# Destination-row fetch reworked from one 256-row window per tile to one 640-row window per edge group, with the plan, pick masks, turning matmuls and window ring to match

A Trainium2 kernel in raw Bass, reviewed for correctness before it was run.

## The reference

~~~python
import numpy as np
import jax
import jax.numpy as jnp
def _softmax(x, axis=-1):
    return jax.nn.softmax(x, axis=axis)
def _gelu(x):
    return jax.nn.gelu(x, approximate=True)
def _silu(x):
    return jax.nn.silu(x)
def _sigmoid(x):
    return jax.nn.sigmoid(x)
def _layernorm(x, axis=-1, eps=1e-05):
    m = jnp.mean(x, axis=axis, keepdims=True)
    v = jnp.var(x, axis=axis, keepdims=True)
    return (x - m) / jnp.sqrt(v + eps)
def _scatter_add(tgt, idx, src, axis=0):
    return tgt.at[idx].add(src)
def _segment_sum(src, seg, n):
    return jax.ops.segment_sum(src, seg, n)
kernel_name = 'mk_gnn_resnorm_d1_gnn_r32_52b116'
def setup_inputs(seed: int=0):
    np.random.seed(seed)
    _w = jnp.asarray
    def _rec_inputs():
        import jax
        import jax.numpy as jnp
        _gk = jax.random.key(seed)
        x = -0.000202 + 1 * jax.random.normal(jax.random.fold_in(_gk, 1), (50000, 128), jnp.float32)
        src = jax.random.randint(jax.random.fold_in(_gk, 2), (50000,), 0, 50000, jnp.int32)
        dst = jax.random.randint(jax.random.fold_in(_gk, 3), (50000,), 0, 50000, jnp.int32)
        _o = jnp.argsort(dst, stable=True)
        src = src[_o]
        dst = dst[_o]
        edge_attr_16 = 0.000254156 + 0.999948 * jax.random.normal(jax.random.fold_in(_gk, 11), (50000, 16), jnp.float32)
        return (x, src, dst, edge_attr_16)
    x, src, dst, edge_attr_16 = _rec_inputs()
    def _L0_gnn_setup():
        import jax, jax.numpy as jnp
        import numpy as np
        N = 50000
        E = 25000
        D = 128
        DE = 16
        key = jax.random.key(seed)
        ks = jax.random.split(key, 12)
        def lin(k, fan_in, fan_out):
            bound = 1.0 / np.sqrt(fan_in)
            kw, kb = jax.random.split(k)
            W = jax.random.uniform(kw, (fan_in, fan_out), jnp.float32, -bound, bound)
            b = jax.random.uniform(kb, (fan_out,), jnp.float32, -bound, bound)
            return (W, b)
        x = jax.random.normal(ks[0], (N, D), jnp.float32)
        edge_index = jax.random.randint(ks[1], (2, E), 0, N, jnp.int64)
        edge_attr = jax.random.normal(ks[2], (E, DE), jnp.float32)
        eW1, eb1 = lin(ks[3], 2 * D + DE, D)
        eW2, eb2 = lin(ks[4], D, D)
        nW1, nb1 = lin(ks[5], 2 * D, D)
        nW2, nb2 = lin(ks[6], D, D)
        return {'x': x, 'edge_index': edge_index, 'edge_attr': edge_attr, 'eW1': eW1, 'eb1': eb1, 'eW2': eW2, 'eb2': eb2, 'nW1': nW1, 'nb1': nb1, 'nW2': nW2, 'nb2': nb2}
    _L0_gnn_all = _L0_gnn_setup()
    _L0_gnn_in = {k: v for k, v in _L0_gnn_all.items() if k in ('eW1', 'eb1', 'eW2', 'eb2', 'nW1', 'nb1', 'nW2', 'nb2')}
    del _L0_gnn_all
    return {'x': x, 'src': src, 'dst': dst, 'edge_attr_16': edge_attr_16, 'L0_gnn_eW1': _L0_gnn_in['eW1'], 'L0_gnn_eb1': _L0_gnn_in['eb1'], 'L0_gnn_eW2': _L0_gnn_in['eW2'], 'L0_gnn_eb2': _L0_gnn_in['eb2'], 'L0_gnn_nW1': _L0_gnn_in['nW1'], 'L0_gnn_nb1': _L0_gnn_in['nb1'], 'L0_gnn_nW2': _L0_gnn_in['nW2'], 'L0_gnn_nb2': _L0_gnn_in['nb2']}
def reference(x, src, dst, edge_attr_16, L0_gnn_eW1, L0_gnn_eb1, L0_gnn_eW2, L0_gnn_eb2, L0_gnn_nW1, L0_gnn_nb1, L0_gnn_nW2, L0_gnn_nb2):
    import jax
    import jax.numpy as jnp
    def _L0_gnn_ref(x, edge_index, edge_attr, eW1, eb1, eW2, eb2, nW1, nb1, nW2, nb2):
        import jax, jax.numpy as jnp
        import numpy as np
        N = 50000
        E = 25000
        D = 128
        DE = 16
        row, col = (edge_index[0], edge_index[1])
        edge_input = jnp.concatenate([x[row], x[col], edge_attr], axis=-1)
        h = jax.nn.silu(edge_input @ eW1 + eb1)
        m_ij = jax.nn.silu(h @ eW2 + eb2)
        agg = jax.ops.segment_sum(m_ij, row, num_segments=x.shape[0])
        node_input = jnp.concatenate([x, agg], axis=-1)
        update = jax.nn.silu(node_input @ nW1 + nb1) @ nW2 + nb2
        return x + update
    edge_index = jnp.stack([src, dst])
    x = _layernorm(x + _L0_gnn_ref(x, edge_index, edge_attr_16, L0_gnn_eW1, L0_gnn_eb1, L0_gnn_eW2, L0_gnn_eb2, L0_gnn_nW1, L0_gnn_nb1, L0_gnn_nW2, L0_gnn_nb2), axis=-1)
    return x
_drawn_inputs = setup_inputs
def setup_inputs(seed=0):
    import zlib
    import numpy as np
    out = dict(_drawn_inputs(seed))
    spreads = {}
    factors = {'edge_attr_16': 8.0,
     'L0_gnn_eW1': 8.0,
     'L0_gnn_eb1': 23.045,
     'L0_gnn_eW2': 7.953,
     'L0_gnn_eb2': 54.405,
     'L0_gnn_nb1': 8.0,
     'L0_gnn_nb2': 3.605}
    for name, (base, spread) in spreads.items():
        noise = np.random.default_rng([zlib.crc32(name.encode()), seed]).standard_normal(out[name].shape)
        drawn = base * np.exp(spread * noise) if base else spread * noise
        out[name] = jnp.asarray(drawn.astype(out[name].dtype))
    for name, factor in factors.items():
        out[name] = (out[name] * factor).astype(out[name].dtype)
    return out
~~~

## The kernel before

This version passed the check below.

Parts that the change does not touch are left out, as marked.

~~~python
from contextlib import ExitStack
import concourse.bass as bass
from concourse import mybir
P = 128
D = 128
TILES = 4
GROUP = TILES * P
WINDOW = 2 * P
EPS = 1e-5
BUCKET = 80
SLOTS = P
BUCKETS_IN_BLOCK = 8
NODE_ROWS = BUCKET * BUCKETS_IN_BLOCK // P
BLOCK = P * NODE_ROWS
BLOCK_ROWS = SLOTS * BUCKETS_IN_BLOCK
HALF = BLOCK // 2
ROW = D + 4
FINE = 5
BANK = 512
CHUNK = 14
PAUSES = 11, 20
F32 = mybir.dt.float32
F16 = mybir.dt.float16
BF16 = mybir.dt.bfloat16
I32 = mybir.dt.int32
ALU = mybir.AluOpType
ACT = mybir.ActivationFunctionType
AX = mybir.AxisListType
X_SRC = 26
WINDOWS = 3
ROWS_IN = 3
ATTR = 3
Q = 8
LEAD, SHORT = X_SRC + 2, 6
LATE, LATE_X = 3 * X_SRC, 9
SLOTS_IN = 4
X_FROM, X_OVER = 8, 70
HOLD = 14
OWN = 8
SELF_FROM = 14
SELF = 2
Y = 4
ACT_ROWS = 3
FILL = 8
ADDED_TILES = 31
def padded_edges(E):
    return (E + GROUP - 1) // GROUP * GROUP
def gnn_kernel(nc, E, x, xT, src_all, src_idx, dst_idx, dst_g, attrT, w1s, w1d, w1a, eb1, w2, eb2, nw1a, nb1, nw1b, nw2, nb2,
               out):
    N = x.shape[0]
    DE = attrT.shape[0]
    GROUPS = dst_g.shape[0]
    COLS = GROUPS * TILES
    BUCKETS = N // BUCKET
    BLOCKS = N // BLOCK
    LAST_P = N - BLOCKS * BLOCK
    NODE_BLOCKS = BLOCKS + 1
    STORED = NODE_BLOCKS - HOLD
    PADS = GROUPS * GROUP - E
    EDGE_TILES = (E + P - 1) // P
    TABLE_BLOCKS = (BLOCK * NODE_BLOCKS // BUCKET + PADS + BUCKETS_IN_BLOCK - 1) // BUCKETS_IN_BLOCK
    COARSES = BUCKETS // FINE
    BANK_COLS = COLS // 4
    ALL = COLS + GROUP
    SPLIT = BANK
    assert BUCKETS * BUCKET == N and LAST_P == BUCKET and COARSES * FINE == BUCKETS and COARSES <= P
    assert SELF_FROM + NODE_BLOCKS < GROUPS and LATE < SELF_FROM + STORED and SELF_FROM > X_SRC - LEAD + 4
    assert BANK_COLS * 4 == COLS and BANK_COLS * FINE <= BANK and COLS % CHUNK == 0 and GROUPS <= P
    table = nc.dram_tensor("table", (TABLE_BLOCKS * BLOCK_ROWS, ROW), F32, kind="Internal").ap()
    edges_dram = nc.dram_tensor("edges_dram", (GROUPS, 3 * GROUP), F16, kind="Internal").ap()
    own_dram = nc.dram_tensor("own_dram", (1, 3 * GROUP), F16, kind="Internal").ap()
    first_dram = nc.dram_tensor("first_dram", (GROUPS, TILES), I32, kind="Internal").ap()
    rows_dram = nc.dram_tensor("rows_dram", (P, COLS), I32, kind="Internal").ap()
    u0_dram = nc.dram_tensor("u0_dram", (STORED, P, BLOCK), F32, kind="Internal").ap()
    q_dram = nc.dram_tensor("q_dram", (P, D), F32, kind="Internal").ap()
    with ExitStack() as ctx:
        def sb(name, shape, dt=F32):
            return ctx.enter_context(nc.sbuf_tensor(name, shape, dt))
        def sem(name):
            return ctx.enter_context(nc.semaphore(name))
        psum = [ctx.enter_context(nc.psum_tensor(f"psum{i}", [P, 2 * SPLIT], F32)) for i in range(4)]
# ... lines 82 to 88 left out
        w_attr = sb("w_attr", [DE, D])
        b_e1, b_e2, b_n1 = sb("b_e1", [P, 1]), sb("b_e2", [P, 1]), sb("b_n1", [P, 1])
        b_n2, b_parts, ones_bf = sb("b_n2", [P, D]), sb("b_parts", [P, D], BF16), sb("ones_bf", [P, P], BF16)
        ident = sb("ident", [P, P])
        earlier = sb("earlier", [P, P], F16)
        minus_half = sb("minus_half", [P, NODE_ROWS])
        row_f, part_f = sb("row_f", [P, 2]), sb("part_f", [P, 1])
        local_ids = sb("local_ids", [P, BUCKET])
        first_row = sb("first_row", [1, COLS], I32)
        idx_src, idx_dst = sb("idx_src", [P, COLS], I32), sb("idx_dst", [P, COLS], I32)
        bucket, local, base_row = sb("bucket", [P, ALL]), sb("local", [P, COLS]), sb("base_row", [P, COLS])
        in_tile, own_rows = sb("in_tile", [P, COLS]), sb("own_rows", [P, COLS], I32)
        pos = sb("pos", [P, COLS], I32)
        is_fine = sb("is_fine", [P, COLS, FINE], F16)
        before_tile = sb("before_tile", [P, FINE, COLS + 1], F16)
        ring = sb("ring", [P, X_SRC * TILES * D])
        x_src = [ring[:, s * TILES * D:(s + 1) * TILES * D] for s in range(X_SRC)]
        windows = sb("windows", [P, WINDOWS * TILES * 2 * D])
        window = [windows[:, s * TILES * 2 * D:(s + 1) * TILES * 2 * D].rearrange("p (t c) -> p t c", t=TILES)
                  for s in range(WINDOWS)]
        edge_rows = sb("edge_rows", [P, ROWS_IN * 3 * GROUP], F16)
        edges = [edge_rows[:, s * 3 * GROUP:(s + 1) * 3 * GROUP] for s in range(ROWS_IN)]
        work = sb("work", [P, 12 * GROUP])
        pick = [work[:, s * 2 * GROUP:(s + 1) * 2 * GROUP].rearrange("p (r e) -> p r e", r=2) for s in range(2)]
        xsT, xdT, hT, mT = ([work[:, (4 + 2 * k + s) * GROUP:(5 + 2 * k + s) * GROUP] for s in range(2)] for k in range(4))
        attr = [sb(f"attr{s}", [DE, GROUP]) for s in range(ATTR)]
        is_coarseT = [sb(f"is_coarseT{s}", [P, GROUP], F16) for s in range(2)]
        same = sb("same", [P, TILES, P], F16)
        hit, look = sb("hit", [P, TILES, FINE]), sb("look", [P, TILES])
        qs = sb("qs", [P, Q * TILES * ROW])
# ... lines 119 to 121 left out
        with ExitStack() as plan:
            def tmp(name, shape, dt=F32):
                return plan.enter_context(nc.sbuf_tensor(name, shape, dt))
# ... lines 125 to 130 left out
            whole_i, whole, part, low = (tmp("whole_i", [P, ALL], I32), tmp("whole", [P, ALL]), tmp("part", [P, ALL]),
                                         tmp("low", [P, ALL]))
            coarse, fine = tmp("coarse", [P, ALL]), tmp("fine", [P, COLS], F16)
            own_homes = tmp("own_homes", [P, 2 * CHUNK * COARSES], F16)
            sums = tmp("sums", [P, FINE, COLS + 1])
            dst_i = tmp("dst_i", [GROUPS, TILES, P], I32)
            dst_min, dst_max, dst_first = (tmp(n, [GROUPS, TILES]) for n in ("dst_min", "dst_max", "dst_first"))
            first_i = tmp("first_i", [GROUPS, TILES], I32)
            reach, fullest = tmp("reach", [GROUPS, TILES]), tmp("fullest", [P, 1])
            worst, worst_all, fits = tmp("worst", [P, 1]), tmp("worst_all", [1, 1]), tmp("fits", [1, 1])
            b_high, b_mid = tmp("b_high", [P, D], BF16), tmp("b_mid", [P, D], BF16)
            edges_b = tmp("edges_b", [GROUPS, 3, GROUP], F16)
        own_b = before_tile[0:1, :, :].rearrange("p f c -> p (f c)")[:, 0:3 * GROUP].rearrange("p (a e) -> p a e", a=3)
        is_coarse = []
        for tile, bytes_in in ((work[:, :].bitcast(F16), 48 * GROUP), (qs[:, :].bitcast(F16), Q * TILES * ROW * 4),
                               (windows[:, :].bitcast(F16), WINDOWS * TILES * 2 * D * 4), (edge_rows, ROWS_IN * 6 * GROUP),
                               (own_homes, 4 * CHUNK * COARSES)):
            for k in range(bytes_in // (2 * CHUNK * COARSES)):
                is_coarse.append(tile[:, k * CHUNK * COARSES:(k + 1) * CHUNK * COARSES].rearrange("p (c f) -> p c f", f=COARSES))
        HOMES = len(is_coarse)
        own_x = [sb(f"own_x{s}", [P, BLOCK])[:, :] for s in range(OWN)]
        own_u0 = [sb(f"own_u0{s}", [P, BLOCK])[:, :] for s in range(OWN)]
        xT_in = [sb(f"xT_in{s}", [P, BLOCK]) for s in range(SELF)]
        u0_out = [sb(f"u0_out{s}", [P, BLOCK]) for s in range(SELF)]
        def carve(tile, at, count, size):
            return [tile[:, at + s * size:at + (s + 1) * size] for s in range(count)], at + count * size
        slots_in, at = carve(ring, 0, SLOTS_IN, BUCKETS_IN_BLOCK * ROW)
# ... lines 158 to 170 left out
        shift, at = carve(windows, at, Y, NODE_ROWS)
        minus_mean, at = carve(windows, at, Y, NODE_ROWS)
        stats = [a.rearrange("p (r s) -> p r s", r=NODE_ROWS) for a in stats]
        moments = [a.rearrange("p (r s) -> p r s", r=NODE_ROWS) for a in moments]
        s_idx_src, s_idx_dst, s_src_i, s_dst_i, s_weights = (
            sem(n) for n in ("s_idx_src", "s_idx_dst", "s_src_i", "s_dst_i", "s_weights"))
        s_slot_i, s_iota, s_consts, s_ident, s_empty, s_fill = (
            sem(n) for n in ("s_slot_i", "s_iota", "s_consts", "s_ident", "s_empty", "s_fill"))
        s_plan, s_ids, s_is_fine, s_is_coarse, s_count_mm, s_sums, s_before_tile, s_worst, s_fit_mm, s_fits_i = (
            sem(n) for n in ("s_plan", "s_ids", "s_is_fine", "s_is_coarse", "s_count_mm", "s_sums", "s_before_tile",
                             "s_worst", "s_fit_mm", "s_fits_i"))
        s_first, s_edges_b, s_plan_out, s_first_row, s_own_rows, s_q_tail = (
            sem(n) for n in ("s_first", "s_edges_b", "s_plan_out", "s_first_row", "s_own_rows", "s_q_tail"))
        s_rows_out, s_row1, s_q_out, s_window_clear = (
            sem(n) for n in ("s_rows_out", "s_row1", "s_q_out", "s_window_clear"))
# ... lines 186 to 209 left out
        WEIGHT_LOADS = 11
        FILL_BLOCKS = [(b, min(FILL, NODE_BLOCKS - b)) for b in range(0, NODE_BLOCKS, FILL)]
# ... lines 212 to 283 left out
        def _(sp):
            sp.dma_start(idx_src[:], src_idx).then_inc(s_idx_src, 16)
            sp.dma_start(src_i[:], src_all).then_inc(s_src_i, 16)
            sp.dma_start(dst_i[:], dst_g.rearrange("g (t p) -> g t p", p=P)).then_inc(s_dst_i, 16)
            for dst_sb, src_dram in ((w_src, w1s), (w_dst, w1d), (w_attr, w1a), (w_e2, w2), (w_agg, nw1b), (w_self, nw1a),
                                     (w_out, nw2)):
                sp.dma_start(dst_sb[:], src_dram).then_inc(s_weights, 16)
            for dst_sb, src_dram in ((b_e1, eb1), (b_e2, eb2), (b_n1, nb1)):
                sp.dma_start(dst_sb[:], src_dram.rearrange("(p a) -> p a", a=1)).then_inc(s_weights, 16)
            sp.dma_start(b_n2[:], nb2.partition_broadcast(P)).then_inc(s_weights, 16)
            sp.dma_start(idx_dst[:], dst_idx).then_inc(s_idx_dst, 16)
            def load_attr(g):
                if g >= GROUPS:
                    return
                wait(sp, s_h_mm, g - ATTR + 1)
                sp.dma_start(attr[g % ATTR][:], attrT[:, g * GROUP:(g + 1) * GROUP]).then_inc(s_attr[g % ATTR], 16)
            def load_edges(rows, g):
                if g >= GROUPS:
                    return
                wait(sp, s_in_tile_row, g - ROWS_IN + 1)
                sp.dma_start(edges[g % ROWS_IN], rows.partition_broadcast(P)).then_inc(s_edges[g % ROWS_IN], 16)
            for g in range(ATTR):
                load_attr(g)
            sp.wait_ge(s_first, 1)
            sp.dma_start(first_dram, first_i[:]).then_inc(s_plan_out, 16)
            sp.wait_ge(s_edges_b, 2)
            sp.dma_start(edges_dram, edges_b[:].rearrange("g a e -> g (a e)")).then_inc(s_plan_out, 16)
            sp.dma_start(own_dram, own_b.rearrange("g a e -> g (a e)")).then_inc(s_plan_out, 16)
            sp.wait_ge(s_plan_out, 48)
            sp.dma_start(first_row[:], first_dram.rearrange("(a g) t -> a (g t)", a=1)).then_inc(s_first_row, 16)
            sp.wait_ge(s_first_row, 16)
            sp.wait_ge(s_fits_i, 1)
            fit = sp.value_load(fits_i[0:1, 0:1], min_val=0, max_val=1)
            def load_windows(g):
                if g >= GROUPS:
                    return
                wait(sp, s_dst_turned, g - WINDOWS + 1)
                for t in range(TILES):
                    at = sp.value_load(first_row[0:1, g * TILES + t:g * TILES + t + 1], min_val=0, max_val=N - WINDOW)
                    sp.dma_start(window[g % WINDOWS][:, t, :], x[bass.ds(at, WINDOW), :].rearrange("(p r) d -> p (r d)", p=P)
                                 ).then_inc(s_window[g % WINDOWS], 16)
            def pass_on_gathered(g):
                if g >= GROUPS:
                    return
                wait(sp, s_dst_gathered[g % WINDOWS], (g // WINDOWS + 1) * (16 * TILES))
                sp.sem_inc(s_window[g % WINDOWS], 16 * TILES)
            def serve_self(g):
                i = g - SELF_FROM + 1
                if 0 <= i - 2 < STORED:
                    store_u0(i - 2)
                if i == 0:
                    sp.wait_ge(s_fill, 16 * len(FILL_BLOCKS))
                    sp.wait_ge(s_ident, 1)
                    sp.wait_ge(s_iota, 2)
                    sp.wait_ge(s_pos, 1)
                if 0 <= i < NODE_BLOCKS:
                    b = self_block(i)
                    wait(sp, s_self_mm, halves_before(i - SELF + 1))
                    n = halves(b)[-1].stop
                    sp.dma_start(xT_in[i % SELF][:, 0:n], xT[b][:, 0:n]).then_inc(s_xT_in[i % SELF], 16)
                if STORED <= i < NODE_BLOCKS:
                    b = self_block(i)
                    sp.wait_ge(s_src_turned, LATE)
                    sp.dma_start(x_in[b], rows_of(x, b)).then_inc(s_xu_in[b], 16)
            def store_u0(i):
                n = halves(self_block(i))[-1].stop
                sp.wait_ge(s_u0, halves_before(i + 1))
                sp.dma_start(u0_dram[i][:, 0:n], u0_out[i % SELF][:, 0:n]).then_inc(s_u0_out[i % SELF], 16)
            with sp.If_eq(sp.to_reg(fit), 1):
                for g in range(-3, GROUPS):
                    load_edges(edges_dram[min(g + 3, GROUPS - 1)], g + 3)
                    load_windows(g + 3)
                    if g >= 0:
                        load_attr(g + 3)
                    serve_self(g)
            with sp.Else():
                for g in range(-3, GROUPS):
                    load_edges(own_dram[0], g + 3)
                    serve_self(g)
                    pass_on_gathered(g + 3)
                    if g >= 0:
                        load_attr(g + 3)
            sp.wait_ge(s_src_turned, GROUPS)
            def load_x(b):
                p, r, _ = node_shape(b)
                wait(sp, s_y, b - HOLD + 1)
# ... lines 370 to 386 left out
                    load_u0(c)
            for s in range(3):
                sp.wait_ge(s_out[s], 16 * ((NODE_BLOCKS - s + 2) // 3))
        @block.gpsimd
        def _(pool):
            pool.iota(slot_i[:], [[0, BUCKETS_IN_BLOCK]], base=0, channel_multiplier=1).then_inc(s_slot_i, 1)
            pool.iota(row_i[:], [[1, 2]], base=0, channel_multiplier=2).then_inc(s_iota, 1)
            pool.iota(own_b.rearrange("a k e -> a (k e)"), [[0, 3 * TILES], [2, P]], base=0, channel_multiplier=0,
                      allow_small_or_imprecise_dtypes=True).then_inc(s_edges_b, 1)
            pool.iota(bucket_i[:], [[1, COARSES]], base=0, channel_multiplier=0).then_inc(s_iota, 1)
            def gather(rows, idx, g, t, done):
                pool.indirect_dma_start(
                    rows, None, x[:, :], bass.IndirectOffsetOnAxis(ap=idx[:, g * TILES + t:g * TILES + t + 1], axis=0)
                ).then_inc(done, 16)
# ... lines 401 to 405 left out
                    gather(x_src[x_slot(g)][:, t * D:(t + 1) * D], idx_src, g, t, s_gathered[pair(g)])
            def gather_dst(g):
                if g >= GROUPS:
                    return
                wait(pool, s_dst_turned, g - WINDOWS + 1)
                for t in range(TILES):
                    gather(window[g % WINDOWS][:, t, 0:D], idx_dst, g, t, s_dst_gathered[g % WINDOWS])
            pool.memset(ones[:], 1.0).then_inc(s_consts, 1)
            pool.memset(minus_half[:], -0.5).then_inc(s_consts, 1)
            pool.wait_ge(s_consts, 2)
            pool.affine_select(out=ident[:], in_=ones[:], compare_op=ALU.is_equal, fill=0.0, base=0,
                               pattern=[[-1, P]], channel_multiplier=1).then_inc(s_ident, 1)
            pool.affine_select(out=earlier_f[:], in_=ones[:], compare_op=ALU.is_gt, fill=0.0, base=0,
                               pattern=[[-1, P]], channel_multiplier=1).then_inc(s_consts, 1)
            pool.wait_ge(s_idx_src, 16)
            for g in range(X_SRC):
                if g == PAUSES[0]:
                    pool.wait_ge(s_count_mm, COLS // CHUNK - HOMES)
                if g == PAUSES[1]:
                    pool.wait_ge(s_count_mm, COLS // CHUNK)
                gather_src(g)
            pool.wait_ge(s_fits_i, 1)
# ... lines 428 to 436 left out
            def add_rows(g):
                wait(pool, s_q, 2 * (g + 1))
                for t in range(tiles_of(g)):
                    c = g * TILES + t
                    pool.dma_start(row1[0:1, :], rows_dram[:, c:c + 1].rearrange("p a -> a p"),
                                   allow_slow_non_contiguous=True).then_inc(s_row1, 16)
                    pool.dma_start(q_dram, q[g % Q][:, t, 0:D]).then_inc(s_q_out, 16)
                    pool.wait_ge(s_row1, 16 * (c + 1))
# ... lines 445 to 476 left out
            def node_rstd(b):
# ... lines 478 to 489 left out
                pool.tensor_tensor(shift[b % Y][0:p, 0:r], minus_mean[b % Y][0:p, 0:r], rstd[b % Y][0:p, 0:r],
                                   ALU.mult).then_inc(s_shift, 1)
            def scale_rest(b):
                p, r, _ = node_shape(b)
# ... lines 494 to 505 left out
        def _(pe):
            pe.wait_ge(s_is_fine, 1)
            for c in range(COLS):
                if c % CHUNK == 0:
                    pe.wait_ge(s_is_coarse, c // CHUNK + 1)
                o = c % BANK_COLS * FINE
                last = nc.tensor.matmul(p_count[c // BANK_COLS][0:COARSES, o:o + FINE], is_coarse[c // CHUNK % HOMES][:, c % CHUNK, :],
                                        is_fine[:, c, :], start=True, stop=True)
                if c % CHUNK == CHUNK - 1:
                    last.then_inc(s_count_mm, 1)
            pe.wait_ge(s_ident, 1)
            pe.wait_ge(s_worst, 1)
            nc.tensor.matmul(p_fit, worst[:], ident[:], start=True, stop=True).then_inc(s_fit_mm, 1)
            pe.wait_ge(s_weights, 16 * WEIGHT_LOADS)
            def turn_src(g):
                if g >= GROUPS:
                    return
                wait(pe, s_gathered[pair(g)], pair_gathered(g))
                wait(pe, s_xsT, g)
                for t in range(TILES):
                    last = nc.tensor.transpose(p_src[:, t * P:(t + 1) * P], x_src[x_slot(g)][:, t * D:(t + 1) * D], ident[:])
                last.then_inc(s_src_turned, 1)
            def turn_dst(g):
                if g >= GROUPS:
                    return
                wait(pe, s_window[g % WINDOWS], 16 * TILES * (g // WINDOWS + 1))
                wait(pe, s_pick, g + 1)
                wait(pe, s_xdT, g)
                for t in range(TILES):
                    for r in range(2):
                        last = nc.tensor.matmul(p_dst[:, t * P:(t + 1) * P], window[g % WINDOWS][:, t, r * D:(r + 1) * D],
                                                pick[g % 2][:, r, t * P:(t + 1) * P], start=r == 0, stop=r == 1)
                last.then_inc(s_dst_turned, 1)
            def look_up(g):
                if g >= GROUPS:
                    return
                wait(pe, s_is_coarseT, g + 1)
                wait(pe, s_pos, g)
                for t in range(TILES):
                    last = nc.tensor.matmul(p_look[:, t * FINE:(t + 1) * FINE], is_coarseT[g % 2][0:COARSES, t * P:(t + 1) * P],
                                            before_tile[0:COARSES, :, g * TILES + t], start=True, stop=True)
                last.then_inc(s_look_mm, 1)
            def self_mm(g, a):
                i = g - SELF_FROM
                if not 0 <= i < NODE_BLOCKS or a >= len(halves(self_block(i))):
                    return
                wait(pe, s_xT_in[i % SELF], loads_in(SELF, i))
                wait(pe, s_u0, halves_before(i) + a)
                cols = halves(self_block(i))[a]
                nc.tensor.matmul(p_self[:, 0:cols.stop - cols.start], w_self[:], xT_in[i % SELF][:, cols], start=True, stop=True
                                 ).then_inc(s_self_mm, 1)
            def q_mm(g):
                wait(pe, s_mT, g + 1)
                wait(pe, s_q, 2 * (g - 1))
                for t in range(TILES):
                    last = nc.tensor.matmul(p_q[g % 2][:, t * D:(t + 1) * D], mT[g % 2][:, t * P:(t + 1) * P], w_agg[:],
                                            start=True, stop=True)
                last.then_inc(s_q_mm, 1)
            pe.wait_ge(s_before_tile, 1)
            turn_src(0)
            turn_dst(0)
            look_up(0)
            for g in range(GROUPS):
                wait(pe, s_attr[g % ATTR], 16 * (g // ATTR + 1))
                wait(pe, s_hT, g)
                nc.tensor.matmul(p_h, w_attr[:], attr[g % ATTR][:], start=True, stop=False)
                wait(pe, s_xsT, g + 1)
                nc.tensor.matmul(p_h, w_src[:], xsT[g % 2], start=False, stop=False)
                wait(pe, s_xdT, g + 1)
                nc.tensor.matmul(p_h, w_dst[:], xdT[g % 2], start=False, stop=True).then_inc(s_h_mm, 1)
                turn_dst(g + 1)
                self_mm(g, 0)
# ... lines 578 to 687 left out
        def _(dve):
            V = nc.vector
            V.memset(empty[:], 0.0).then_inc(s_empty, 1)
            dve.wait_ge(s_slot_i, 1)
            dve.wait_ge(s_empty, 1)
            V.tensor_copy(empty[:].rearrange("p (b c) -> p b c", c=ROW)[:, :, D], slot_i[:]).then_inc(s_empty, 1)
            V.memset(worst[:], 0.0).then_inc(s_plan, 1)
            def floor_div(of, by, steps):
                V.tensor_scalar(whole_i[:], of[:], 1.0 / by, 0.25 / by, ALU.mult, ALU.add).then_inc(s_plan, 1)
                dve.wait_ge(s_plan, steps + 1)
                V.tensor_copy(whole[:], whole_i[:]).then_inc(s_plan, 1)
# ... lines 699 to 701 left out
                dve.wait_ge(s_plan, steps + 3)
                V.tensor_scalar(low[:], part[:], 0.0, None, ALU.is_lt).then_inc(s_plan, 1)
                dve.wait_ge(s_plan, steps + 4)
            def quotient(out):
                V.tensor_tensor(out, whole[:], low[:], ALU.subtract).then_inc(s_plan, 1)
            dve.wait_ge(s_src_i, 16)
            V.tensor_copy(src_f[:], src_i[:]).then_inc(s_plan, 1)
# ... lines 709 to 711 left out
            V.scalar_tensor_tensor(out=local[:], in0=low[:, 0:COLS], scalar=float(BUCKET), in1=part[:, 0:COLS], op0=ALU.mult,
                                   op1=ALU.add).then_inc(s_plan, 1)
            dve.wait_ge(s_plan, 8)
            floor_div(bucket, FINE, 8)
            quotient(coarse[:])
            V.scalar_tensor_tensor(out=fine[:], in0=low[:, 0:COLS], scalar=float(FINE), in1=part[:, 0:COLS], op0=ALU.mult,
                                   op1=ALU.add).then_inc(s_plan, 1)
            dve.wait_ge(s_plan, 14)
            for v in range(FINE):
                last = V.tensor_scalar(is_fine[:, :, v], fine[:], float(v), None, ALU.is_equal)
            last.then_inc(s_is_fine, 1)
            dve.wait_ge(s_dst_i, 16)
            V.tensor_reduce(dst_min[:], dst_i[:], AX.X, ALU.min)
            V.tensor_reduce(dst_max[:], dst_i[:], AX.X, ALU.max).then_inc(s_plan, 1)
            dve.wait_ge(s_plan, 15)
            V.tensor_scalar(dst_first[:], dst_min[:], float(N - WINDOW), None, ALU.min).then_inc(s_plan, 1)
            dve.wait_ge(s_plan, 16)
            V.tensor_copy(first_i[:], dst_first[:]).then_inc(s_first, 1)
            V.tensor_copy(edges_b[:, 1, :], coarse[0:GROUPS, COLS:ALL])
            V.tensor_copy(edges_b[:, 2, :], bucket[0:GROUPS, COLS:ALL])
            V.tensor_tensor(edges_b[:, 0, :].rearrange("g (t p) -> g t p", p=P), dst_i[:],
                            dst_first[:].unsqueeze(2).to_broadcast([GROUPS, TILES, P]), ALU.subtract).then_inc(s_edges_b, 1)
            dve.wait_ge(s_iota, 2)
            V.tensor_copy(coarse_ids[:], bucket_i[:]).then_inc(s_plan, 1)
            dve.wait_ge(s_plan, 17)
            for c in range(COLS):
                if c % CHUNK == 0 and c >= HOMES * CHUNK:
                    dve.wait_ge(s_count_mm, c // CHUNK - HOMES + 1)
                last = V.tensor_scalar(is_coarse[c // CHUNK % HOMES][:, c % CHUNK, :], coarse_ids[:], coarse[:, c:c + 1], None,
                                       ALU.is_equal)
                if c % CHUNK == CHUNK - 1:
                    last.then_inc(s_is_coarse, 1)
            V.tensor_tensor(reach[:], dst_max[:], dst_first[:], ALU.subtract).then_inc(s_plan, 1)
            V.tensor_copy(row_f[:], row_i[:])
            V.tensor_copy(part_f[:], slot_i[:, 0:1])
            V.tensor_copy(local_ids[:].rearrange("p (r n) -> p r n", r=NODE_ROWS),
                          bucket_i[:, 0:BUCKET].rearrange("p (n r) -> p r n", r=NODE_ROWS))
            dve.wait_ge(s_plan, 18)
            V.tensor_reduce(worst[0:GROUPS, :], reach[:], AX.X, ALU.max).then_inc(s_plan, 1)
            V.memset(sums[:, :, 0:1], 0.0)
            dve.wait_ge(s_consts, 3)
            V.tensor_copy(earlier[:], earlier_f[:]).then_inc(s_ids, 1)
            for k in range(4):
                cols = slice(1 + k * BANK_COLS, 1 + (k + 1) * BANK_COLS)
                dve.wait_ge(s_count_mm, ((k + 1) * BANK_COLS + CHUNK - 1) // CHUNK)
                for v in range(FINE):
# ... lines 758 to 760 left out
                    V.tensor_tensor_scan(out=sums[0:COARSES, v, cols], data0=ones[0:COARSES, 0:BANK_COLS], data1=counts,
                                         initial=sums[0:COARSES, v, cols.start - 1:cols.start] if k > 0 else 0.0,
                                         op0=ALU.mult, op1=ALU.add).then_inc(s_sums, 1)
            dve.wait_ge(s_sums, 4 * FINE)
            V.tensor_reduce(fullest[0:COARSES, :], sums[0:COARSES, :, COLS], AX.X, ALU.max).then_inc(s_plan, 1)
            dve.wait_ge(s_plan, 20)
            V.scalar_tensor_tensor(out=worst[0:COARSES, :], in0=fullest[0:COARSES, :], scalar=(WINDOW - 1) / SLOTS,
                                   in1=worst[0:COARSES, :], op0=ALU.mult, op1=ALU.max).then_inc(s_worst, 1)
            dve.wait_ge(s_plan_out, 48)
            V.tensor_copy(before_tile[0:COARSES, :, :], sums[0:COARSES, :, :]).then_inc(s_before_tile, 1)
            for s in range(Q):
                V.memset(q[s][:, :, D:ROW], 0.0).then_inc(s_q_tail, 1)
            dve.wait_ge(s_fit_mm, 1)
            V.tensor_reduce(worst_all[:], p_fit, AX.X, ALU.max).then_inc(s_plan, 1)
            dve.wait_ge(s_plan, 21)
            V.tensor_scalar(fits[:], worst_all[:], float(WINDOW - 1), None, ALU.is_le).then_inc(s_plan, 1)
            dve.wait_ge(s_plan, 22)
            V.tensor_copy(fits_i[:], fits[:]).then_inc(s_fits_i, 1)
            floor_div(bucket, BUCKETS_IN_BLOCK, 22)
            V.tensor_tensor(src_f[:], whole[:], low[:], ALU.subtract).then_inc(s_plan, 1)
            V.scalar_tensor_tensor(out=base_row[:], in0=low[:, 0:COLS], scalar=float(BUCKETS_IN_BLOCK), in1=part[:, 0:COLS],
                                   op0=ALU.mult, op1=ALU.add).then_inc(s_plan, 1)
            dve.wait_ge(s_plan, 28)
            V.scalar_tensor_tensor(out=base_row[:], in0=src_f[:, 0:COLS], scalar=float(BLOCK_ROWS), in1=base_row[:],
                                   op0=ALU.mult, op1=ALU.add).then_inc(s_plan, 1)
            dve.wait_ge(s_plan, 29)
            V.scalar_tensor_tensor(out=own_rows[:], in0=local[:], scalar=float(BUCKETS_IN_BLOCK), in1=base_row[:],
                                   op0=ALU.mult, op1=ALU.add).then_inc(s_own_rows, 1)
            dve.wait_ge(s_weights, 16 * WEIGHT_LOADS)
            dve.wait_ge(s_own_rows, 1)
# ... lines 791 to 794 left out
            dve.wait_ge(s_b_parts, 2)
            V.tensor_tensor(b_left, b_n2[:], b_high[:], ALU.subtract).then_inc(s_b_parts, 1)
            dve.wait_ge(s_b_parts, 3)
            V.tensor_copy(b_mid[:], b_left).then_inc(s_b_parts, 1)
            V.tensor_scalar(b_sum, b_high[:], ident[:, 0:1], None, ALU.mult).then_inc(s_b_parts, 1)
            dve.wait_ge(s_b_parts, 5)
            V.tensor_tensor(b_low, b_left, b_mid[:], ALU.subtract).then_inc(s_b_parts, 1)
            V.scalar_tensor_tensor(out=b_sum, in0=b_mid[:], scalar=ident[:, 1:2], in1=b_sum, op0=ALU.mult, op1=ALU.add
                                   ).then_inc(s_b_parts, 1)
# ... lines 804 to 814 left out
            def compare_edges(g):
                if g >= GROUPS:
                    return
                wait(dve, s_edges[g % ROWS_IN], 16 * (g // ROWS_IN + 1))
                wait(dve, s_dst_turned, g - 1)
                places, coarses, buckets = (edges[g % ROWS_IN][:, k * GROUP:(k + 1) * GROUP] for k in range(3))
                for r in range(2):
                    last = V.tensor_scalar(pick[g % 2][:, r, :], places, row_f[:, r:r + 1], None, ALU.is_equal)
                last.then_inc(s_pick, 1)
                wait(dve, s_look_mm, g - 1)
                V.tensor_scalar(is_coarseT[g % 2][:], coarses, part_f[:, 0:1], None, ALU.is_equal).then_inc(s_is_coarseT, 1)
                for t in range(TILES):
                    c = g * TILES + t
                    last = V.scalar_tensor_tensor(out=same[:, t, :], in0=buckets[:, t * P:(t + 1) * P], scalar=bucket[:, c:c + 1],
                                                  in1=earlier[:], op0=ALU.is_equal, op1=ALU.mult, accum_out=in_tile[:, c:c + 1])
                last.then_inc(s_in_tile, 1)
                dve.wait_ge(s_in_tile, g + 1)
                cols = slice(g * TILES, (g + 1) * TILES)
                V.scalar_tensor_tensor(out=base_row[:, cols], in0=in_tile[:, cols], scalar=float(BUCKETS_IN_BLOCK),
                                       in1=base_row[:, cols], op0=ALU.mult, op1=ALU.add).then_inc(s_in_tile_row, 1)
            def find_pos(g):
                if g >= GROUPS:
# ... lines 837 to 841 left out
                dve.wait_ge(s_hit, g + 1)
                V.tensor_reduce(look[:], hit[:], AX.X, ALU.add).then_inc(s_look, 1)
                dve.wait_ge(s_look, g + 1)
                dve.wait_ge(s_in_tile_row, g + 1)
                V.scalar_tensor_tensor(out=pos[:, cols], in0=look[:], scalar=float(BUCKETS_IN_BLOCK), in1=base_row[:, cols],
                                       op0=ALU.mult, op1=ALU.add).then_inc(s_pos, 1)
            def copy_q(g):
                wait(dve, s_scattered[g % Q], 16 * tiles_before(g, Q))
# ... lines 850 to 892 left out
def kernel(**inputs):
# ... lines 894 to 898 left out
    N, E = x.shape[0], src.shape[0]
    pads = padded_edges(E) - E
    def by_partition(idx):
        return idx.reshape(-1, P).T
    def by_group(idx):
        rows = idx.reshape(-1, GROUP)
        return np.concatenate([rows, np.zeros((P - len(rows), GROUP), idx.dtype)])
    def by_block(x):
        blocks, last = N // BLOCK, N % BLOCK
        rows = np.zeros((blocks + 1, D, BLOCK), x.dtype)
# ... lines 909 to 911 left out
        return rows
    no_node = ((-(-N // BLOCK) * BLOCK) + BUCKET * np.arange(pads)).astype(src.dtype)
    dst_padded = np.concatenate([dst, np.full(pads, N - 1, dst.dtype)])
    src_padded = np.concatenate([src, no_node])
    eW1, nW1 = a["L0_gnn_eW1"], a["L0_gnn_nW1"]
    arrays = {
        "x_d": x, "xT_d": by_block(x),
        "src_all_d": np.concatenate([by_partition(src_padded), by_group(src_padded)], axis=1),
        "src_idx_d": by_partition(np.concatenate([src, np.zeros(pads, src.dtype)])),
        "dst_idx_d": by_partition(dst_padded), "dst_g_d": dst_padded.reshape(-1, GROUP),
        "attrT_d": np.concatenate([attr.T, np.zeros((attr.shape[1], pads), attr.dtype)], axis=1),
        "w1s_d": eW1[:D], "w1d_d": eW1[D:2 * D], "w1a_d": eW1[2 * D:], "eb1_d": a["L0_gnn_eb1"],
        "w2_d": a["L0_gnn_eW2"], "eb2_d": a["L0_gnn_eb2"],
        "nw1a_d": nW1[:D], "nb1_d": a["L0_gnn_nb1"], "nw1b_d": nW1[D:],
        "nw2_d": a["L0_gnn_nW2"], "nb2_d": a["L0_gnn_nb2"],
    }
    arrays = {k: np.ascontiguousarray(v) for k, v in arrays.items()}
    nc = bacc.Bacc("TRN2", target_bir_lowering=False, num_devices=1)
    args = [nc.dram_tensor(k, v.shape, mybir.dt.from_np(v.dtype), kind="ExternalInput").ap() for k, v in arrays.items()]
    out = nc.dram_tensor("out", (N, D), F32, kind="ExternalOutput").ap()
# ... lines 932 to 935 left out
~~~

## The change

Edges are sorted by destination, so the four tiles of a group need nearly consecutive rows of x. The change replaces four overlapping 256-row loads per group with a single 640-row load from a zero-padded copy `x_wide`. Row block j then serves tile j-1 as its upper half and tile j as its lower half. The pick mask is laid out tile by tile, so each row block needs one matmul over up to 256 adjacent columns: five matmuls per group instead of eight. The smaller slots pay for a fourth window in flight.

~~~diff
--- before.py
+++ after.py
@@ -5,8 +5,10 @@
 D = 128
 TILES = 4
 GROUP = TILES * P
 WINDOW = 2 * P
+SPAN = TILES + 1
+FRONT, BACK = P, SPAN * P
 EPS = 1e-5
 BUCKET = 80
 SLOTS = P
 BUCKETS_IN_BLOCK = 8
@@ -26,9 +28,9 @@
 ALU = mybir.AluOpType
 ACT = mybir.ActivationFunctionType
 AX = mybir.AxisListType
 X_SRC = 26
-WINDOWS = 3
+WINDOWS = 4
 ROWS_IN = 3
 ATTR = 3
 Q = 8
 LEAD, SHORT = X_SRC + 2, 6
@@ -44,9 +46,9 @@
 FILL = 8
 ADDED_TILES = 31
 def padded_edges(E):
     return (E + GROUP - 1) // GROUP * GROUP
-def gnn_kernel(nc, E, x, xT, src_all, src_idx, dst_idx, dst_g, attrT, w1s, w1d, w1a, eb1, w2, eb2, nw1a, nb1, nw1b, nw2, nb2,
+def gnn_kernel(nc, E, x, x_wide, xT, src_all, src_idx, dst_idx, dst_g, attrT, w1s, w1d, w1a, eb1, w2, eb2, nw1a, nb1, nw1b, nw2, nb2,
                out):
     N = x.shape[0]
     DE = attrT.shape[0]
     GROUPS = dst_g.shape[0]
@@ -68,9 +70,9 @@
     assert BANK_COLS * 4 == COLS and BANK_COLS * FINE <= BANK and COLS % CHUNK == 0 and GROUPS <= P
     table = nc.dram_tensor("table", (TABLE_BLOCKS * BLOCK_ROWS, ROW), F32, kind="Internal").ap()
     edges_dram = nc.dram_tensor("edges_dram", (GROUPS, 3 * GROUP), F16, kind="Internal").ap()
     own_dram = nc.dram_tensor("own_dram", (1, 3 * GROUP), F16, kind="Internal").ap()
-    first_dram = nc.dram_tensor("first_dram", (GROUPS, TILES), I32, kind="Internal").ap()
+    first_dram = nc.dram_tensor("first_dram", (GROUPS, 1), I32, kind="Internal").ap()
     rows_dram = nc.dram_tensor("rows_dram", (P, COLS), I32, kind="Internal").ap()
     u0_dram = nc.dram_tensor("u0_dram", (STORED, P, BLOCK), F32, kind="Internal").ap()
     q_dram = nc.dram_tensor("q_dram", (P, D), F32, kind="Internal").ap()
     with ExitStack() as ctx:
@@ -91,26 +93,25 @@
         b_n2, b_parts, ones_bf = sb("b_n2", [P, D]), sb("b_parts", [P, D], BF16), sb("ones_bf", [P, P], BF16)
         ident = sb("ident", [P, P])
         earlier = sb("earlier", [P, P], F16)
         minus_half = sb("minus_half", [P, NODE_ROWS])
-        row_f, part_f = sb("row_f", [P, 2]), sb("part_f", [P, 1])
+        row_f = sb("row_f", [P, 2])
         local_ids = sb("local_ids", [P, BUCKET])
-        first_row = sb("first_row", [1, COLS], I32)
+        first_row = sb("first_row", [1, GROUPS], I32)
         idx_src, idx_dst = sb("idx_src", [P, COLS], I32), sb("idx_dst", [P, COLS], I32)
         bucket, local, base_row = sb("bucket", [P, ALL]), sb("local", [P, COLS]), sb("base_row", [P, COLS])
         in_tile, own_rows = sb("in_tile", [P, COLS]), sb("own_rows", [P, COLS], I32)
         pos = sb("pos", [P, COLS], I32)
         is_fine = sb("is_fine", [P, COLS, FINE], F16)
         before_tile = sb("before_tile", [P, FINE, COLS + 1], F16)
         ring = sb("ring", [P, X_SRC * TILES * D])
         x_src = [ring[:, s * TILES * D:(s + 1) * TILES * D] for s in range(X_SRC)]
-        windows = sb("windows", [P, WINDOWS * TILES * 2 * D])
-        window = [windows[:, s * TILES * 2 * D:(s + 1) * TILES * 2 * D].rearrange("p (t c) -> p t c", t=TILES)
-                  for s in range(WINDOWS)]
+        windows = sb("windows", [P, WINDOWS * SPAN * D])
+        window = [windows[:, s * SPAN * D:(s + 1) * SPAN * D].rearrange("p (j d) -> p j d", j=SPAN) for s in range(WINDOWS)]
         edge_rows = sb("edge_rows", [P, ROWS_IN * 3 * GROUP], F16)
         edges = [edge_rows[:, s * 3 * GROUP:(s + 1) * 3 * GROUP] for s in range(ROWS_IN)]
         work = sb("work", [P, 12 * GROUP])
-        pick = [work[:, s * 2 * GROUP:(s + 1) * 2 * GROUP].rearrange("p (r e) -> p r e", r=2) for s in range(2)]
+        pick = [work[:, s * 2 * GROUP:(s + 1) * 2 * GROUP] for s in range(2)]
         xsT, xdT, hT, mT = ([work[:, (4 + 2 * k + s) * GROUP:(5 + 2 * k + s) * GROUP] for s in range(2)] for k in range(4))
         attr = [sb(f"attr{s}", [DE, GROUP]) for s in range(ATTR)]
         is_coarseT = [sb(f"is_coarseT{s}", [P, GROUP], F16) for s in range(2)]
         same = sb("same", [P, TILES, P], F16)
@@ -133,18 +134,20 @@
             coarse, fine = tmp("coarse", [P, ALL]), tmp("fine", [P, COLS], F16)
             own_homes = tmp("own_homes", [P, 2 * CHUNK * COARSES], F16)
             sums = tmp("sums", [P, FINE, COLS + 1])
             dst_i = tmp("dst_i", [GROUPS, TILES, P], I32)
-            dst_min, dst_max, dst_first = (tmp(n, [GROUPS, TILES]) for n in ("dst_min", "dst_max", "dst_first"))
-            first_i = tmp("first_i", [GROUPS, TILES], I32)
-            reach, fullest = tmp("reach", [GROUPS, TILES]), tmp("fullest", [P, 1])
+            dst_rel = tmp("dst_rel", [GROUPS, TILES, P])
+            tile_i = tmp("tile_i", [GROUPS, TILES], I32)
+            dst_min, dst_max, dst_first, below = (tmp(n, [GROUPS, 1]) for n in ("dst_min", "dst_max", "dst_first", "below"))
+            first_i = tmp("first_i", [GROUPS, 1], I32)
+            reach, fullest = tmp("reach", [GROUPS, 1]), tmp("fullest", [P, 1])
             worst, worst_all, fits = tmp("worst", [P, 1]), tmp("worst_all", [1, 1]), tmp("fits", [1, 1])
             b_high, b_mid = tmp("b_high", [P, D], BF16), tmp("b_mid", [P, D], BF16)
             edges_b = tmp("edges_b", [GROUPS, 3, GROUP], F16)
         own_b = before_tile[0:1, :, :].rearrange("p f c -> p (f c)")[:, 0:3 * GROUP].rearrange("p (a e) -> p a e", a=3)
         is_coarse = []
         for tile, bytes_in in ((work[:, :].bitcast(F16), 48 * GROUP), (qs[:, :].bitcast(F16), Q * TILES * ROW * 4),
-                               (windows[:, :].bitcast(F16), WINDOWS * TILES * 2 * D * 4), (edge_rows, ROWS_IN * 6 * GROUP),
+                               (windows[:, :].bitcast(F16), WINDOWS * SPAN * D * 4), (edge_rows, ROWS_IN * 6 * GROUP),
                                (own_homes, 4 * CHUNK * COARSES)):
             for k in range(bytes_in // (2 * CHUNK * COARSES)):
                 is_coarse.append(tile[:, k * CHUNK * COARSES:(k + 1) * CHUNK * COARSES].rearrange("p (c f) -> p c f", f=COARSES))
         HOMES = len(is_coarse)
@@ -173,10 +176,12 @@
         stats = [a.rearrange("p (r s) -> p r s", r=NODE_ROWS) for a in stats]
         moments = [a.rearrange("p (r s) -> p r s", r=NODE_ROWS) for a in moments]
         s_idx_src, s_idx_dst, s_src_i, s_dst_i, s_weights = (
             sem(n) for n in ("s_idx_src", "s_idx_dst", "s_src_i", "s_dst_i", "s_weights"))
+        s_tile_i = sem("s_tile_i")
         s_slot_i, s_iota, s_consts, s_ident, s_empty, s_fill = (
             sem(n) for n in ("s_slot_i", "s_iota", "s_consts", "s_ident", "s_empty", "s_fill"))
+        s_rel = sem("s_rel")
         s_plan, s_ids, s_is_fine, s_is_coarse, s_count_mm, s_sums, s_before_tile, s_worst, s_fit_mm, s_fits_i = (
             sem(n) for n in ("s_plan", "s_ids", "s_is_fine", "s_is_coarse", "s_count_mm", "s_sums", "s_before_tile",
                              "s_worst", "s_fit_mm", "s_fits_i"))
         s_first, s_edges_b, s_plan_out, s_first_row, s_own_rows, s_q_tail = (
@@ -317,17 +322,16 @@
             def load_windows(g):
                 if g >= GROUPS:
                     return
                 wait(sp, s_dst_turned, g - WINDOWS + 1)
-                for t in range(TILES):
-                    at = sp.value_load(first_row[0:1, g * TILES + t:g * TILES + t + 1], min_val=0, max_val=N - WINDOW)
-                    sp.dma_start(window[g % WINDOWS][:, t, :], x[bass.ds(at, WINDOW), :].rearrange("(p r) d -> p (r d)", p=P)
-                                 ).then_inc(s_window[g % WINDOWS], 16)
+                at = sp.value_load(first_row[0:1, g:g + 1], min_val=0, max_val=N + FRONT)
+                sp.dma_start(window[g % WINDOWS], x_wide[bass.ds(at, SPAN * P), :].rearrange("(j p) d -> p j d", p=P)
+                             ).then_inc(s_window[g % WINDOWS], 16)
             def pass_on_gathered(g):
                 if g >= GROUPS:
                     return
                 wait(sp, s_dst_gathered[g % WINDOWS], (g // WINDOWS + 1) * (16 * TILES))
-                sp.sem_inc(s_window[g % WINDOWS], 16 * TILES)
+                sp.sem_inc(s_window[g % WINDOWS], 16)
             def serve_self(g):
                 i = g - SELF_FROM + 1
                 if 0 <= i - 2 < STORED:
                     store_u0(i - 2)
@@ -349,19 +353,21 @@
                 n = halves(self_block(i))[-1].stop
                 sp.wait_ge(s_u0, halves_before(i + 1))
                 sp.dma_start(u0_dram[i][:, 0:n], u0_out[i % SELF][:, 0:n]).then_inc(s_u0_out[i % SELF], 16)
             with sp.If_eq(sp.to_reg(fit), 1):
+                load_windows(0)
                 for g in range(-3, GROUPS):
                     load_edges(edges_dram[min(g + 3, GROUPS - 1)], g + 3)
-                    load_windows(g + 3)
+                    load_windows(g + WINDOWS)
                     if g >= 0:
                         load_attr(g + 3)
                     serve_self(g)
             with sp.Else():
+                pass_on_gathered(0)
                 for g in range(-3, GROUPS):
                     load_edges(own_dram[0], g + 3)
                     serve_self(g)
-                    pass_on_gathered(g + 3)
+                    pass_on_gathered(g + WINDOWS)
                     if g >= 0:
                         load_attr(g + 3)
             sp.wait_ge(s_src_turned, GROUPS)
             def load_x(b):
@@ -389,10 +395,11 @@
                 sp.wait_ge(s_out[s], 16 * ((NODE_BLOCKS - s + 2) // 3))
         @block.gpsimd
         def _(pool):
             pool.iota(slot_i[:], [[0, BUCKETS_IN_BLOCK]], base=0, channel_multiplier=1).then_inc(s_slot_i, 1)
-            pool.iota(row_i[:], [[1, 2]], base=0, channel_multiplier=2).then_inc(s_iota, 1)
-            pool.iota(own_b.rearrange("a k e -> a (k e)"), [[0, 3 * TILES], [2, P]], base=0, channel_multiplier=0,
+            pool.iota(row_i[:], [[P, 2]], base=0, channel_multiplier=1).then_inc(s_iota, 1)
+            pool.iota(tile_i[:], [[P, TILES]], base=0, channel_multiplier=0).then_inc(s_tile_i, 1)
+            pool.iota(own_b.rearrange("a k e -> a (k e)"), [[0, 3 * TILES], [1, P]], base=0, channel_multiplier=0,
                       allow_small_or_imprecise_dtypes=True).then_inc(s_edges_b, 1)
             pool.iota(bucket_i[:], [[1, COARSES]], base=0, channel_multiplier=0).then_inc(s_iota, 1)
             def gather(rows, idx, g, t, done):
                 pool.indirect_dma_start(
@@ -408,9 +415,9 @@
                 if g >= GROUPS:
                     return
                 wait(pool, s_dst_turned, g - WINDOWS + 1)
                 for t in range(TILES):
-                    gather(window[g % WINDOWS][:, t, 0:D], idx_dst, g, t, s_dst_gathered[g % WINDOWS])
+                    gather(window[g % WINDOWS][:, t, :], idx_dst, g, t, s_dst_gathered[g % WINDOWS])
             pool.memset(ones[:], 1.0).then_inc(s_consts, 1)
             pool.memset(minus_half[:], -0.5).then_inc(s_consts, 1)
             pool.wait_ge(s_consts, 2)
             pool.affine_select(out=ident[:], in_=ones[:], compare_op=ALU.is_equal, fill=0.0, base=0,
@@ -527,15 +534,16 @@
                 last.then_inc(s_src_turned, 1)
             def turn_dst(g):
                 if g >= GROUPS:
                     return
-                wait(pe, s_window[g % WINDOWS], 16 * TILES * (g // WINDOWS + 1))
+                wait(pe, s_window[g % WINDOWS], 16 * (g // WINDOWS + 1))
                 wait(pe, s_pick, g + 1)
                 wait(pe, s_xdT, g)
-                for t in range(TILES):
-                    for r in range(2):
-                        last = nc.tensor.matmul(p_dst[:, t * P:(t + 1) * P], window[g % WINDOWS][:, t, r * D:(r + 1) * D],
-                                                pick[g % 2][:, r, t * P:(t + 1) * P], start=r == 0, stop=r == 1)
+                for j in (1, 3, 2, 0, 4):
+                    tiles = slice(max(j - 1, 0) * P, min(j + 1, TILES) * P)
+                    places = slice(max(2 * j - 1, 0) * P, min(2 * j + 1, 2 * TILES) * P)
+                    last = nc.tensor.matmul(p_dst[:, tiles], window[g % WINDOWS][:, j, :], pick[g % 2][:, places],
+                                            start=j % 2 == 1, stop=True, skip_group_check=True)
                 last.then_inc(s_dst_turned, 1)
             def look_up(g):
                 if g >= GROUPS:
                     return
@@ -720,18 +728,23 @@
             for v in range(FINE):
                 last = V.tensor_scalar(is_fine[:, :, v], fine[:], float(v), None, ALU.is_equal)
             last.then_inc(s_is_fine, 1)
             dve.wait_ge(s_dst_i, 16)
-            V.tensor_reduce(dst_min[:], dst_i[:], AX.X, ALU.min)
-            V.tensor_reduce(dst_max[:], dst_i[:], AX.X, ALU.max).then_inc(s_plan, 1)
+            dve.wait_ge(s_tile_i, 1)
+            V.tensor_tensor(dst_rel[:], dst_i[:], tile_i[:].unsqueeze(2).to_broadcast([GROUPS, TILES, P]), ALU.subtract
+                            ).then_inc(s_rel, 1)
+            dve.wait_ge(s_rel, 1)
+            V.tensor_reduce(dst_min[:], dst_rel[:].rearrange("g t p -> g (t p)"), AX.X, ALU.min)
+            V.tensor_reduce(dst_max[:], dst_rel[:].rearrange("g t p -> g (t p)"), AX.X, ALU.max).then_inc(s_plan, 1)
             dve.wait_ge(s_plan, 15)
-            V.tensor_scalar(dst_first[:], dst_min[:], float(N - WINDOW), None, ALU.min).then_inc(s_plan, 1)
+            V.tensor_scalar(dst_first[:], dst_min[:], -float(FRONT), None, ALU.max).then_inc(s_plan, 1)
             dve.wait_ge(s_plan, 16)
-            V.tensor_copy(first_i[:], dst_first[:]).then_inc(s_first, 1)
+            V.tensor_scalar(first_i[:], dst_first[:], float(FRONT), None, ALU.add).then_inc(s_first, 1)
+            V.tensor_tensor(below[:], dst_first[:], dst_min[:], ALU.subtract)
             V.tensor_copy(edges_b[:, 1, :], coarse[0:GROUPS, COLS:ALL])
             V.tensor_copy(edges_b[:, 2, :], bucket[0:GROUPS, COLS:ALL])
-            V.tensor_tensor(edges_b[:, 0, :].rearrange("g (t p) -> g t p", p=P), dst_i[:],
-                            dst_first[:].unsqueeze(2).to_broadcast([GROUPS, TILES, P]), ALU.subtract).then_inc(s_edges_b, 1)
+            V.tensor_scalar(edges_b[:, 0, :], dst_rel[:].rearrange("g t p -> g (t p)"), dst_first[:, 0:1], None, ALU.subtract
+                            ).then_inc(s_edges_b, 1)
             dve.wait_ge(s_iota, 2)
             V.tensor_copy(coarse_ids[:], bucket_i[:]).then_inc(s_plan, 1)
             dve.wait_ge(s_plan, 17)
             for c in range(COLS):
@@ -742,13 +755,13 @@
                 if c % CHUNK == CHUNK - 1:
                     last.then_inc(s_is_coarse, 1)
             V.tensor_tensor(reach[:], dst_max[:], dst_first[:], ALU.subtract).then_inc(s_plan, 1)
             V.tensor_copy(row_f[:], row_i[:])
-            V.tensor_copy(part_f[:], slot_i[:, 0:1])
             V.tensor_copy(local_ids[:].rearrange("p (r n) -> p r n", r=NODE_ROWS),
                           bucket_i[:, 0:BUCKET].rearrange("p (n r) -> p r n", r=NODE_ROWS))
             dve.wait_ge(s_plan, 18)
-            V.tensor_reduce(worst[0:GROUPS, :], reach[:], AX.X, ALU.max).then_inc(s_plan, 1)
+            V.scalar_tensor_tensor(out=worst[0:GROUPS, :], in0=below[:], scalar=float(WINDOW), in1=reach[:], op0=ALU.mult,
+                                   op1=ALU.max).then_inc(s_plan, 1)
             V.memset(sums[:, :, 0:1], 0.0)
             dve.wait_ge(s_consts, 3)
             V.tensor_copy(earlier[:], earlier_f[:]).then_inc(s_ids, 1)
             for k in range(4):
@@ -818,12 +831,13 @@
                 wait(dve, s_edges[g % ROWS_IN], 16 * (g // ROWS_IN + 1))
                 wait(dve, s_dst_turned, g - 1)
                 places, coarses, buckets = (edges[g % ROWS_IN][:, k * GROUP:(k + 1) * GROUP] for k in range(3))
                 for r in range(2):
-                    last = V.tensor_scalar(pick[g % 2][:, r, :], places, row_f[:, r:r + 1], None, ALU.is_equal)
+                    last = V.tensor_scalar(pick[g % 2].rearrange("p (t r e) -> p t r e", t=TILES, r=2)[:, :, r, :],
+                                           places.rearrange("p (t e) -> p t e", t=TILES), row_f[:, r:r + 1], None, ALU.is_equal)
                 last.then_inc(s_pick, 1)
                 wait(dve, s_look_mm, g - 1)
-                V.tensor_scalar(is_coarseT[g % 2][:], coarses, part_f[:, 0:1], None, ALU.is_equal).then_inc(s_is_coarseT, 1)
+                V.tensor_scalar(is_coarseT[g % 2][:], coarses, row_f[:, 0:1], None, ALU.is_equal).then_inc(s_is_coarseT, 1)
                 for t in range(TILES):
                     c = g * TILES + t
                     last = V.scalar_tensor_tensor(out=same[:, t, :], in0=buckets[:, t * P:(t + 1) * P], scalar=bucket[:, c:c + 1],
                                                   in1=earlier[:], op0=ALU.is_equal, op1=ALU.mult, accum_out=in_tile[:, c:c + 1])
@@ -914,12 +928,14 @@
     dst_padded = np.concatenate([dst, np.full(pads, N - 1, dst.dtype)])
     src_padded = np.concatenate([src, no_node])
     eW1, nW1 = a["L0_gnn_eW1"], a["L0_gnn_nW1"]
     arrays = {
-        "x_d": x, "xT_d": by_block(x),
+        "x_d": x, "x_wide_d": np.concatenate([np.zeros((FRONT, D), x.dtype), x, np.zeros((FRONT + BACK, D), x.dtype)]),
+        "xT_d": by_block(x),
         "src_all_d": np.concatenate([by_partition(src_padded), by_group(src_padded)], axis=1),
         "src_idx_d": by_partition(np.concatenate([src, np.zeros(pads, src.dtype)])),
-        "dst_idx_d": by_partition(dst_padded), "dst_g_d": dst_padded.reshape(-1, GROUP),
+        "dst_idx_d": by_partition(dst_padded),
+        "dst_g_d": np.concatenate([dst, np.arange(N, N + pads).astype(dst.dtype)]).reshape(-1, GROUP),
         "attrT_d": np.concatenate([attr.T, np.zeros((attr.shape[1], pads), attr.dtype)], axis=1),
         "w1s_d": eW1[:D], "w1d_d": eW1[D:2 * D], "w1a_d": eW1[2 * D:], "eb1_d": a["L0_gnn_eb1"],
         "w2_d": a["L0_gnn_eW2"], "eb2_d": a["L0_gnn_eb2"],
         "nw1a_d": nW1[:D], "nb1_d": a["L0_gnn_nb1"], "nw1b_d": nW1[D:],
~~~

## The check

The check is the build for the chip, then a run in the instruction-level simulator with its race detector on. The run must end, and the outputs must be finite and agree with the reference within bounds. The ways it can end:

A. it passes
B. a data race: two accesses to the same memory (SBUF, PSUM or DRAM) that nothing orders, a PSUM bank conflict among them
C. a semaphore race: a wait that different increments can meet, or an increment or clear that is not ordered with a wait and can change what the wait sees
D. deadlock or hang: instructions wait on each other for ever, whether the build finds the cycle, the simulator stops, or the run times out
E. NaN or inf turns up in an output or on the way
F. wrong values: finite, but they differ from the reference by more than the check allows
G. a read of memory that was never written or still holds another tile's data, or an access out of bounds
H. the build refuses the kernel: no space, an operand or instruction that the hardware rules do not allow, or a check of the builder such as low-precision accumulation
I. the chip stops the program with an error

## The review, before the run

**PSUM accumulation in `turn_dst` (highest risk).** The loop `for j in (1, 3, 2, 0, 4)` writes `p_dst` with `start=j % 2 == 1`, so both j=1 and j=3 start a group.

- The outputs are j=1: columns 0–255, j=3: 256–511, j=2: 128–383, j=0: 0–127, j=4: 384–511.
- The definition of `p_dst` is not shown. One matmul output must stay within one bank. The outputs of j=1, j=2 and j=3 together rule out a bank boundary anywhere inside the 512 columns, so all five share one 2 KiB bank.
- The Trainium skill's page "PSUM — Partial Sum Buffer" says a starting matmul clears the written-bits of the whole bank in the quadrants it writes, not only its own columns.

Trip by trip:

1. j=1 writes tiles 0 and 1 and sets their bits.
2. j=3 clears every bit in the bank, writes tiles 2 and 3 and sets only theirs.
3. j=2 finds tile 1's bits clear and overwrites it. It adds correctly to tile 2.
4. j=0 overwrites tile 0.
5. j=4 adds correctly to tile 3.

The whole contribution of j=1 is lost. That is tile 0's places of 128 and above, and tile 1's places below 128. Places run over about 128 consecutive values plus a drift of some tens. Roughly one tile in four, about a quarter of all edges, therefore gets a zero row for `x[dst]`.

With `eW1` scaled by 8, the missing term has a standard deviation near 3 in the hidden layer. It reaches the output through the aggregation, well above rounding. Everything stays finite. `skip_group_check=True` removes the check that might have objected. A start on j=1 alone would have been right, because later matmuls overwrite clear columns and add to set ones.

**Index algebra: safe.** `pick` is ordered (t, r, e). Block j needs (j-1, 1) and (j, 0), at positions 2j-1 and 2j, which matches `places`. `row_f` is now p and p+128, matching the `(j p) d` window layout. Column 0 equals the old `part_f`.

**Plan: safe.** `dst_first = max(min, -128)`. `first_i` adds 128 and so is never negative. `below * 256` forces a misfit if clipping happened. Places up to 255 are exact in F16. The pads N..N+175 continue the edge index and pick zero rows. `x_wide` has 50896 rows, and the largest read ends at 50128 + 640 = 50768.

**Semaphores: safe.**
- `s_plan` still reaches 15, 16, 17, 18, 19 and 20 in the same order.
- `s_rel` and `s_tile_i` each have one increment and one wait.
- `s_window` gains 16 per load against `16 * (g // WINDOWS + 1)`.
- `below` has no increment of its own, but it precedes `reach`, whose increment is waited on.

**Window reuse: safe.** `load_windows(0)` plus g+4 over the loop covers 0..97 once. Window g+4 waits for `s_dst_turned` ≥ g+1, the end of the last matmul on that slot. `pick[g % 2]` is rewritten only after `s_dst_turned` ≥ g-1.

**Space.** `windows` shrinks from 3072 to 2560 floats per partition, while `dst_rel` adds 2048 bytes to the temporary area. `is_coarse` homes fall from 18 to 17, and the waits that depend on their number use `HOMES`. The omitted carve lines might have needed the lost 512 floats, a small build risk.

**Fallback branch.** The gathers never write block 4 of a window, yet j=4 reads it. Part of slot 3 is never written at all. The given data should fit: spans are about 128 plus several tens, below 256. This branch should not run.

**Least trusted place:** `start=j % 2 == 1`.

A 11%, B 3%, C 1%, D 2%, E 2%, F 74%, G 3%, H 4%, I 0%.

Forecast: F.

## The result

The version gave wrong values.

~~~text
output 0 (50000, 128): relative error 9.430e-02 (under 2e-2 is asked for); farthest at (36406, 123): 0.24130882322788239 for -1.455761194229126
~~~

## The repair

A later version passed the same check. Against the failing version:

~~~diff
--- before.py
+++ after.py
@@ -536,19 +536,19 @@
                 if g >= GROUPS:
                     return
                 wait(pe, s_window[g % WINDOWS], 16 * (g // WINDOWS + 1))
                 wait(pe, s_pick, g + 1)
                 wait(pe, s_xdT, g)
                 for j in (1, 3, 2, 0, 4):
                     tiles = slice(max(j - 1, 0) * P, min(j + 1, TILES) * P)
                     places = slice(max(2 * j - 1, 0) * P, min(2 * j + 1, 2 * TILES) * P)
                     last = nc.tensor.matmul(p_dst[:, tiles], window[g % WINDOWS][:, j, :], pick[g % 2][:, places],
-                                            start=j % 2 == 1, stop=True, skip_group_check=True)
+                                            start=j == 1, stop=j == 4, skip_group_check=True)
                 last.then_inc(s_dst_turned, 1)
             def look_up(g):
                 if g >= GROUPS:
                     return
                 wait(pe, s_is_coarseT, g + 1)
                 wait(pe, s_pos, g)
                 for t in range(TILES):
                     last = nc.tensor.matmul(p_look[:, t * FINE:(t + 1) * FINE], is_coarseT[g % 2][0:COARSES, t * P:(t + 1) * P],
                                             before_tile[0:COARSES, :, g * TILES + t], start=True, stop=True)
~~~

## Why

**The fault.** It lies in two lines of `turn_dst`: `for j in (1, 3, 2, 0, 4):` together with `start=j % 2 == 1, stop=True, skip_group_check=True)`. Both j=1 and j=3 carry a start, and j=0 and j=2 later have to add to what j=1 wrote.

From `tiles`, the output columns of `p_dst` are:

- j=1: 0–255
- j=3: 256–511
- j=2: 128–383
- j=0: 0–127
- j=4: 384–511

A matmul output may not cross a bank. The outputs of j=1, j=2 and j=3 overlap in a chain, so all 512 columns lie in one bank. Each output has D = 128 partitions, so every quadrant is written.

The Trainium skill's page "PSUM — Partial Sum Buffer" states that a starting matmul clears the written-bits of the whole 2 KiB bank in the quadrants it touches, and leaves the data alone. A later matmul without start adds where the bit is set and overwrites where it is clear.

For each group this gives:

1. j=1 writes tiles 0 and 1 and sets their bits.
2. j=3 clears all bits of the bank, then writes tiles 2 and 3 and sets only theirs.
3. j=2 overwrites tile 1 and adds to tile 2.
4. j=0 overwrites tile 0.
5. j=4 adds to tile 3.

Nothing of j=1 survives. Row block 1 serves tile 0's places of 128 and above and tile 1's places below 128. Those edges enter the edge network with zeros in place of `x[dst]`. As places run over about 128 consecutive values plus a drift, this is about a quarter of the edges. In the `Else` branch `own_b` gives every tile places 0–127, so tile 1 alone would be lost, again a quarter.

The rest of the pipeline carries the wrong but finite messages into the aggregation. That matches the report: relative error 9.430e-02, and one element at 0.24130882322788239 for -1.455761194229126.

The version before was not exposed. For each tile it ran `start=r == 0, stop=r == 1` back to back, so a group was complete before the next start cleared the bits.

**The repair.** `start=j == 1` cures it:

1. j=1 clears the bank once and writes columns 0–255.
2. j=3 finds clear bits and overwrites 256–511.
3. j=2, j=0 and j=4 find set bits everywhere and add.

`stop=j == 4` changed in the same line. By the same page the last-matmul flag has no observable effect on hardware, so it should not be needed there; a run with only the start changed is not shown. `skip_group_check=True` stays as it was, so the repair silenced no further check. Window layout, plan, pick masks and semaphores are untouched by the repair and the later version passes, so they did not cause the failure.

**Not settled.** No run shows which branch was taken, which edges reach row 36406, or how 9.430e-02 follows number by number. The part of `skip_group_check` in getting past the group check is not run.

## On a chip

It would do the same harm on a chip, silently. The PSUM page of the Trainium skill reports as measured on trn2 that a second starting matmul in the same bank and quadrant makes the first group's next matmul overwrite its partial sum, with no error raised.

## The review in hindsight

The review was right in letter and cause. The deciding step was to write out the five column ranges, infer one bank from their overlap although the definition of `p_dst` was left out, and follow the written-bits trip by trip through j=1, 3, 2, 0, 4. It also named the later repair: "A start on j=1 alone would have been right".

One flaw is real but had no effect on the forecast. On the fallback branch it states "Part of slot 3 is never written at all". The printed code declares a semaphore `s_window_clear`, and the lines that use it are left out, so the windows may be cleared there. The claim should have been marked as open.

The closing of the fallback with "This branch should not run" rests on an estimate of the data's spans. The fault does not depend on it, because j=1 is lost in either branch.

## What to carry to other kernels

When separate PSUM accumulations are merged into overlapping, wider matmuls, list each output's bank, quadrants, columns and start flag in issue order and follow the written-bits. A start clears the bits of the whole bank in the quadrants it writes, so a second start is harmless only if nothing still has to be added to what lies there. For overlapping outputs in one bank that write the same partitions, check that the first matmul carries the start and that none of the later ones does: clear columns are overwritten and set ones are added to. A start does not clear quadrants that its own output does not write, so outputs on other partitions need their own check. Treat a flag that skips the group check as a reason to do this count by hand.
